# A change to a kernel

A Trainium2 kernel in raw Bass. Each change is traced through the code before it is run; then its result is given, and at the end why.

## The inputs

From the reference program:

~~~python
kernel_name = 'mk_conv_attn_hybrid_d2_conv_nchw512_r4_4c7895'
~~~

The reference program's inputs, by name, type and shape:

~~~text
x: float32 [4, 128, 16, 16]
L0_conv_wq: float32 [16, 128]
L0_conv_bq: float32 [16]
L0_conv_wk: float32 [16, 128]
L0_conv_bk: float32 [16]
L0_conv_wv: float32 [128, 128]
L0_conv_bv: float32 [128]
L0_conv_gamma: float32 [1]
L1_attn_Wk: float32 [128, 128]
L1_attn_Wq: float32 [128, 128]
L1_attn_Wv: float32 [128, 128]
L1_ffn_gate_w: float32 [8, 128]
L1_ffn_w1: float32 [8, 512, 128]
L1_ffn_b1: float32 [8, 512]
L1_ffn_w2: float32 [8, 128, 512]
L1_ffn_b2: float32 [8, 128]
~~~

## The kernel

This version passes the check below. Parts that the changes do not touch are left out, as marked.

~~~python
import numpy as np
import concourse.bass as bass
from concourse import mybir
from concourse.alu_op_type import AluOpType as ALU
from contextlib import ExitStack
B, C, H, W = 4, 128, 16, 16
TOK = H * W
T = B * TOK
HALF = T // 2
NHALF = T // HALF
C8 = C // 8
QK = 2 * C8
HEADS, DK = 8, 16
E, HID = 8, 512
MT = HID // 128
# ... lines 16 to 24 left out
def hybrid_program(nc, x_in, convw, convb, bv, gamma, attw, gate, w1, w2, b1, b2, consts, out):
# ... lines 26 to 28 left out
    comb_rows_dram = nc.dram_tensor("comb_rows", (NHALF, E, HALF), f32, kind="Internal").ap()
    with ExitStack() as ctx:
        def sb(name, shape, dt=f32):
            return ctx.enter_context(nc.sbuf_tensor(name, shape, dt))
        def sem(name):
            return ctx.enter_context(nc.semaphore(name))
        cst = sb("cst", [128, CONSTS])
        ident, avg, cen = cst[:, ID0:ID0 + 128], cst[:, AVG0:AVG0 + 128], cst[:, CEN0:CEN0 + 128]
        ones_par = cst[:, ONE0:ONE0 + 64].rearrange("p (g c) -> p g c", g=2)
# ... lines 38 to 59 left out
        sq = sb("sq", [128, T])
# ... lines 61 to 66 left out
        S = room[:, 2048:4096].rearrange("p (q w k v) -> p q w k v", q=WQ, w=W4, k=K8)
# ... lines 68 to 80 left out
        comb = sb("comb", [128, NHALF, TILES, E])
# ... lines 82 to 91 left out
        pairs = sb("pairs", [128, 2, 4, TOK])
# ... lines 93 to 103 left out
        PS = ctx.enter_context(nc.psum_tensor("PS", [128, 8, 512], f32))
        x_in_s = [sem(f"x_in{p}") for p in range(NHALF)]
        nv_ready, powers = sem("nv_ready"), sem("powers")
        convb_in, bv_in, czero, tzero = sem("convb_in"), sem("bv_in"), sem("czero"), sem("tzero")
        convw_in, attw_in, cst_in = sem("convw_in"), sem("attw_in"), sem("cst_in")
        w1_in, w2_in = [sem(f"w1_in{e}") for e in range(E)], [sem(f"w2_in{s}") for s in range(2)]
        w1h_ready, w1l_ready = sem("w1h_ready"), sem("w1l_ready")
        gamma_in, share_ready, spin_ready = sem("gamma_in"), sem("share_ready"), sem("spin_ready")
        proj_done, cq_ready, ck_ready = sem("proj_done"), sem("cq_ready"), sem("ck_ready")
        vT_done, vT_ready, energy_done = sem("vT_done"), sem("vT_ready"), sem("energy_done")
        cmax_ready, shifted, exp_ready = sem("cmax_ready"), sem("shifted"), sem("exp_ready")
        csum_ready, crcp_ready, A_ready = sem("csum_ready"), sem("crcp_ready"), sem("A_ready")
        last_A_ready = sem("last_A_ready")
        conv_done, t1_ready = sem("conv_done"), sem("t1_ready")
# ... lines 118 to 124 stand in the diff
        nmT_done, nmT_ready = sem("nmT_done"), sem("nmT_ready")
        score_done, prob_ready, paired, pv_done = sem("score_done"), sem("prob_ready"), sem("paired"), sem("pv_done")
        sums_done = sem("sums_done")
        rcp_ready, att_ready, t2_ready = sem("rcp_ready"), sem("att_ready"), sem("t2_ready")
        logits_done, x2h_ready, x2l_ready = sem("logits_done"), sem("x2h_ready"), sem("x2l_ready")
        gstep, gap_ready, gexp_ready, comb_ready = sem("gstep"), sem("gap_ready"), sem("gexp_ready"), sem("comb_ready")
        onehot_ready, gsum_ready, grcp_ready = sem("onehot_ready"), sem("gsum_ready"), sem("grcp_ready")
        combT_done, combT_ready, comb_out = sem("combT_done"), sem("combT_ready"), sem("comb_out")
        combB_in = [sem(f"combB_in{e}") for e in range(E)]
        w2h_ready, w2l_ready = sem("w2h_ready"), sem("w2l_ready")
        g_high = {name: sem(f"g_high_{name}") for name in ("act", "dve")}
        g_low = sem("g_low")
        up_done, gelu_done, down_done = sem("up_done"), sem("gelu_done"), sem("down_done")
        part_ready, acc_done, out_sent = sem("part_ready"), sem("acc_done"), sem("out_sent")
        block = ctx.enter_context(nc.Block())
        def cols(p):
            return slice(p * HALF, (p + 1) * HALF)
        RAW_BANKS = [((4, 5), (6, 7)), ((2, 3), (4, 5)), ((6, 7), (2, 3)), ((4, 5), (6, 7))]
        SCORE_BANKS = [[(0, 1), (2, 3)], [(0, 1), (4, 5)], [(2, 3), (0, 1)], [(4, 5), (2, 3)]] + 4 * [[(4, 5), (6, 7)]]
        PV_BANK = [6, 0, 4, 4]
        SUM_BANK = [7, 1, 5, 5]
        PAIRED = [True, True, True, False, True, True, True, True]
        NMT_BANK = [((0, 0), (0, TOK)), ((2, 0), (3, 0))]
        VISITS = NHALF * E
        LAGS = [1] * 9 + [2, 3, 4, 2, 3, 4] + [5, 2, 3, 4] * 2 + [5, 2] + [3] * (MT * VISITS - 25)
        STEPS = MT * VISITS
# ... lines 151 to 175 stand in the diff
            p = c.start // HALF
            return tiles[p][g][rows, c.start - p * HALF:c.stop - p * HALF]
        def probs_of(u):
            return (first_probs if u < 2 else shared_probs)[:, u % 2]
        def norm_tiles(n):
# ... lines 181 to 187 stand in the diff
        def weigh_visit(n):
            for k in range(VISITS):
                if n == MT * k + WEIGH_LAG - 2 * (k > E):
                    return k
            return None
        @block.sync
        def _(sp):
            for p in range(NHALF):
                sp.dma_start(x_sb[:, cols(p)], x_in[:, cols(p)]).then_inc(x_in_s[p], 16)
# ... lines 197 to 204 left out
            def comb_everywhere(p, part):
                if part == 0:
                    sp.wait_ge(combT_ready, p + 1)
                    sp.dma_start(comb_rows_dram[p], combT[:, cols(p)]).then_inc(comb_out, 16)
                    sp.wait_ge(comb_out, 16 * (p + 1))
                for e in range(E)[part * E // 2:(part + 1) * E // 2]:
                    if p:
                        sp.wait_ge(part_ready, e + 1)
# ... lines 213 to 216 left out
            for n in range(2):
                half = slice(n * E // 2, (n + 1) * E // 2)
                sp.dma_start(w2_sb[:, half, :], w2[:, half, :]).then_inc(w2_in[n], 16)
            for p in range(NHALF):
                comb_everywhere(p, 0)
                comb_everywhere(p, 1)
            for p in range(NHALF):
                sp.wait_ge(acc_done, E * (p + 1))
                sp.dma_start(out[:, cols(p)], t2[:, cols(p)]).then_inc(out_sent, 16)
            sp.wait_ge(out_sent, 16 * NHALF)
        @block.gpsimd
        def _(pool):
# ... lines 229 to 231 left out
            for p in range(NHALF):
# ... lines 233 to 243 left out
            def low_weights2(e):
                pool.wait_ge(w2h_ready, W2_ORDER.index(e) + 1)
                if e == W2_ORDER[0]:
                    pool.wait_ge(pv_done, 4)
                    pool.wait_ge(sums_done, 4)
                nc.gpsimd.tensor_tensor(w2l[e][:, :], w2_sb[:, e, :], w2h[e][:, :].bitcast(f32), ALU.subtract)\
                    .then_inc(w2l_ready, 1)
            def pair(u, s):
                j = slice(2 * s, 2 * s + 2)
                pool.wait_ge(prob_ready, 2 * u + s + 1)
                if u >= 2:
                    pool.wait_ge(sums_done, u - 1)
                nc.gpsimd.tensor_tensor(pairs[:, u % 2, j, :], probs_of(u)[:, j, 0, :], probs_of(u)[:, j, 1, :],
                                        ALU.add).then_inc(paired, 1)
            def accumulate(k, s, p):
                pool.wait_ge(part_ready, k + 1)
                if not (isinstance(k, int) and k == 0):
                    pool.wait_ge(acc_done, k)
                nc.gpsimd.tensor_tensor(t2[:, cols(p)], t2[:, cols(p)], part[:, s, :], ALU.add).then_inc(acc_done, 1)
            def rstd(n):
                pool.wait_ge(nv_ready, n + 1)
                if n >= 2:
                    pool.wait_ge(spread_done, n - 1)
                k = len(norm_tiles(n))
                nc.gpsimd.tensor_tensor(ny[:, n % 2, 0:k], nv[:, n % 2, 0:k], half_power[:, 0:k], ALU.pow)\
                    .then_inc(rstd_ready, 1)
            def gate_exp(p):
                pool.wait_ge(gap_ready, p + 1)
                nc.gpsimd.tensor_tensor(g_exp[:, :], euler[:, :], g_gap[:, :], ALU.pow).then_inc(gexp_ready, 1)
            pool.wait_ge(powers, 1)
# ... lines 274 to 286 stand in the diff
            rstd(4)
            for n in range(STEPS):
                for p in range(NHALF):
                    if n == GATING[p] + G_EXP:
                        gate_exp(p)
                if n == NORM + 2:
                    rstd(5)
                if n in SCORES:
                    for s in range(2):
                        pair(SCORES[n], s)
# ... lines 297 to 303 left out
        def _(act):
# ... lines 305 to 311 left out
            for p in range(NHALF):
                act.wait_ge(proj_done, p + 1)
                pair = slice(2 * p, 2 * p + 2)
# ... lines 315 to 323 left out
            def norm_square(n):
                c = NORM_COLS[n]
                act.wait_ge(centered, n + 1)
                nc.scalar.activation(sq[:, c], PS[:, CEN_BANK[n], 0:c.stop - c.start], ACT.Square).then_inc(sq_ready, 1)
            def norm_dev(n):
                c = NORM_COLS[n]
                nc.scalar.activation(dev[:, c], PS[:, CEN_BANK[n], 0:c.stop - c.start], ACT.Copy).then_inc(dev_ready, 1)
            def high_weights(e):
                act.wait_ge(w1_in[e], 16)
                nc.scalar.activation(w1h[e][:, :], w1raw[e][:, :], ACT.Copy).then_inc(w1h_ready, 1)
            def high_weights2(e):
                act.wait_ge(w2_in[e // (E // 2)], 16)
                act.wait_ge(w1l_ready, e + 1)
                nc.scalar.activation(w2h[e][:, :], w2_sb[:, e, :], ACT.Copy).then_inc(w2h_ready, 1)
            def high_gelu(n):
                act.wait_ge(gelu_done, n + 1)
                act.wait_ge(down_done, n - GR + 1)
                nc.scalar.activation(Gh[:, n % GR, :], G[:, n % GR, :], ACT.Copy)\
                    .then_inc(g_high["act"], 1)
            def heads_out(n, src, c):
                g = n // 2
                if n % 2 == 0:
                    nc.scalar.activation(part_of(kT, g, slice(None), c), src, ACT.Copy).then_inc(act_kq_ready, 1)
                else:
                    nc.scalar.activation(part_of(qT, g, slice(None), c), src, ACT.Identity, bias=row16).then_inc(act_kq_ready, 1)
            def first_heads(n):
# ... lines 350 to 356 stand in the diff
                act.wait_ge(qkv_done, 8 + n + 1)
                heads_out(n, PS[:, KQ_BANK[n], :], cols(1))
            def values_out(p):
                act.wait_ge(v_done, p + 1)
                act.wait_ge(vzero, 2 * (p + 1))
                dst = vpad[p][:, :, :, :].rearrange("p t h c -> p (t h c)")\
                    .rearrange("p (th r) -> p th r", r=64)
                src = PS[:, V_BANK[p], :].rearrange("p (th r) -> p th r", r=32)
                for par in range(2):
                    nc.scalar.activation(dst[:, :, 48 * par:48 * par + DK], src[:, :, DK * par:DK * (par + 1)], ACT.Copy)\
                        .then_inc(v_ready, 1)
            def exps(u, s):
                banks = SCORE_BANKS[u][s]
                act.wait_ge(score_done, 2 * u + s + 1)
                if u >= 4:
                    act.wait_ge(pv_done, u - 1)
                    act.wait_ge(sums_done, u - 1)
                nc.scalar.activation(probs_of(u)[:, 2 * s:2 * s + 2, :, :].rearrange("p a b c -> p (a b c)"),
                                     PS[:, banks[0]:banks[-1] + 1, :].rearrange("p a b -> p (a b)"), ACT.Exp,
                                     scale=DK ** -0.5).then_inc(prob_ready, 1)
            def gelu(n):
# ... lines 378 to 387 stand in the diff
                act.wait_ge(vT_done, i + 1)
                nc.scalar.activation(vT[:, 4 * i:4 * i + 4, :].rearrange("p a c -> p (a c)"), PS[:, 4 + i, :], ACT.Copy)\
                    .then_inc(vT_ready, 1)
            conv_exp(0)
            conv_exp(1)
            high_weights(0)
# ... lines 394 to 399 left out
            for n in range(2):
                norm_square(n)
            for n in range(2):
                norm_dev(n)
            norm_square(2)
            norm_dev(2)
# ... lines 406 to 416 stand in the diff
            norm_square(3)
            norm_dev(3)
            norm_square(4)
            norm_dev(4)
            other_heads(0)
            load_table(ACT.Gelu)
            other_heads(1)
            for n in range(STEPS):
                if n in SCORES:
                    for s in range(2):
                        exps(SCORES[n], s)
# ... lines 428 to 430 left out
                if n == VALUES_AT:
                    values_out(1)
                if n >= ACT_HIGH:
# ... lines 434 to 436 left out
                if n == NORM:
# ... lines 438 to 440 left out
        def _(dve):
# ... lines 442 to 446 left out
            for p in range(NHALF):
                dve.wait_ge(proj_done, p + 1)
                pair = slice(2 * p, 2 * p + 2)
                nc.vector.tensor_scalar(cq[32:32 + C8, pair, :, :, 1].rearrange("c b w h -> c (b w h)"),
                                        PS[96:96 + C8, p, :], convb_sb[96:96 + C8, 0:1], None, ALU.add).then_inc(cq_ready, 1)
                nc.vector.tensor_scalar(ck[0:C8, pair, :], PS[0:C8, p, 0:TOK].rearrange("c (b n) -> c b n", b=2),
                                        convb_sb[0:C8, 0:1], None, ALU.add).then_inc(ck_ready, 1)
# ... lines 454 to 461 left out
            def sums(q):
                dve.wait_ge(exp_ready, q + 1)
                nc.vector.tensor_reduce(csum[:, q], A[:, q * W4:(q + 1) * W4, :, :], AX.X, ALU.add)\
                    .then_inc(csum_ready, 1)
                dve.wait_ge(csum_ready, q + 1)
                nc.vector.reciprocal(crcp[:, q], csum[:, q]).then_inc(crcp_ready, 1)
# ... lines 468 to 474 left out
            sums(0)
            shift(2)
            sums(1)
            shift(3)
            sums(2)
            sums(3)
# ... lines 481 to 483 left out
            def conv_add(n):
# ... lines 485 to 489 left out
                nc.vector.scalar_tensor_tensor(
                    t1[:, c].rearrange("p (b n) -> p b n", b=k), PS[:, 4 + b:4 + b + k, 0:TOK],
                    gamma_sb[:, 0:1], x_sb[:, c].rearrange("p (b n) -> p b n", b=k),
                    ALU.mult, ALU.add).then_inc(t1_ready, 1)
# ... lines 494 to 498 left out
            def norm_variance(n):
                dve.wait_ge(var_done, n + 1)
                if n >= 2:
                    dve.wait_ge(rstd_ready, n - 1)
                k = len(norm_tiles(n))
                nc.vector.tensor_scalar(nv[:, n % 2, 0:k], PS[:, VAR_BANK[n], 0:k], EPS, None, ALU.add)\
                    .then_inc(nv_ready, 1)
            def norm_out(n):
                dve.wait_ge(dev_ready, n + 1)
                dve.wait_ge(spread_done, n + 1)
                c = NORM_COLS[n]
                nc.vector.tensor_tensor(xn[:, c], dev[:, c], PS[:, VAR_BANK[n], 0:c.stop - c.start],
                                        ALU.mult).then_inc(xn_ready, 1)
            def heads_out(n):
                g = n // 2
                dve.wait_ge(qkv_done, n + 1)
                src, c = PS[:, FIRST_KQ[n], 0:TOK], NORM_COLS[0]
                if n % 2 == 0:
                    nc.vector.tensor_copy(part_of(kT, g, slice(None), c), src).then_inc(dve_kq_ready, 1)
                else:
                    nc.vector.tensor_scalar(part_of(qT, g, slice(None), c), src, row16, None, ALU.add).then_inc(dve_kq_ready, 1)
# ... lines 520 to 531 left out
            def image_max_rows(b):
                tok = slice(b * TOK, (b + 1) * TOK)
                for g in range(2):
                    bank, c = NMT_BANK[b][g]
                    dve.wait_ge(nmT_done, 2 * b + (2 if b == 0 else g + 1))
                    nc.vector.tensor_tensor(part_of(kT, g, slice(None), tok), part_of(kT, g, slice(None), tok), PS[:, bank, c:c + TOK], ALU.add)\
                        .then_inc(nmT_ready, 1)
            def max_rows():
                for g in range(2):
# ... lines 541 to 552 stand in the diff
                nc.vector.reciprocal(att[:, b % 2, :], PS[:, SUM_BANK[b], 0:TOK]).then_inc(rcp_ready, 1)
                dve.wait_ge(rcp_ready, b + 1)
                dve.wait_ge(pv_done, 2 * (b + 1))
                nc.vector.tensor_tensor(att[:, b % 2, :], PS[:, PV_BANK[b], 0:TOK], att[:, b % 2, :], ALU.mult)\
                    .then_inc(att_ready, 1)
                dve.wait_ge(att_ready, b + 1)
                nc.vector.tensor_tensor(t2[:, tok], t1[:, tok], att[:, b % 2, :], ALU.add).then_inc(t2_ready, 1)
            def high_x2(n):
                c = NORM_COLS[n]
                dve.wait_ge(xn_ready, n)
# ... lines 563 to 570 left out
            def top_logits(p):
                dve.wait_ge(logits_done, p + 1)
                for t in range(TILES):
                    last = nc.vector.max(g_top[:, t, :], PS[:, GATE_BANK[p], t * E:(t + 1) * E])
                then(last)
            def top_experts(p):
                for t in range(TILES):
                    last = nc.vector.max_index(g_at[:, t, :], g_top[:, t, :], PS[:, GATE_BANK[p], t * E:(t + 1) * E])
                then(last)
# ... lines 580 to 584 left out
            def top_weights(p):
                dve.wait_ge(gexp_ready, p + 1)
                dve.wait_ge(onehot_ready, 2 * (p + 1))
                nc.vector.tensor_scalar(g_sum[:, :], g_exp[:, :], 1.0, None, ALU.add).then_inc(gsum_ready, 1)
# ... lines 589 to 591 left out
                then(nc.vector.tensor_tensor(g_oh1[:, :, :], g_oh1[:, :, :], g_oh2[:, :, :], ALU.add))
# ... lines 593 to 595 left out
            def comb_rows(p):
                dve.wait_ge(combT_done, p + 1)
                nc.vector.tensor_copy(combT[:, cols(p)], PS[0:E, GATE_BANK[p], :]).then_inc(combT_ready, 1)
            def high_gelu(n):
                dve.wait_ge(gelu_done, n + 1)
                if n == SPLIT0:
                    dve.wait_ge(pv_done, 4)
                    dve.wait_ge(sums_done, 4)
                if n >= SPLIT0 + GR:
                    dve.wait_ge(down_done, n - GR + 1)
                nc.vector.tensor_copy(Gh[:, n % GR, :], G[:, n % GR, :]).then_inc(g_high["dve"], 1)
            def low_gelu(n):
                dve.wait_ge(g_high[high_engine(n)], high_count(n))
                nc.vector.tensor_tensor(Gl[:, n % GR, :], G[:, n % GR, :], Gh[:, n % GR, :].bitcast(f32), ALU.subtract)\
                    .then_inc(g_low, 1)
            def weigh(k):
                dve.wait_ge(down_done, MT * (k + 1))
                dve.wait_ge(combB_in[k % E], 16 * (k // E + 1))
                if k >= 2:
                    dve.wait_ge(acc_done, k - 1)
                nc.vector.scalar_tensor_tensor(part[:, k % 2, :], PS[:, Y_BANK[k % 2], :], b2_sb[:, k % E:k % E + 1],
                                               combB[:, k % E, :], ALU.add, ALU.mult).then_inc(part_ready, 1)
            for n in range(3):
                conv_add(n)
# ... lines 620 to 625 stand in the diff
            dve.wait_ge(vzero, 2)
# ... lines 627 to 633 stand in the diff
            raw_max(2, 1)
# ... lines 635 to 642 stand in the diff
            norm_variance(4)
            for n in range(3, 5):
                norm_out(n)
                high_x2(n)
            for n in range(3, 5):
                low_x2(n)
            for n in range(STEPS):
# ... lines 650 to 655 left out
                if n == NORM + 1:
                    norm_variance(5)
                if n == NORM + 3:
# ... lines 659 to 664 left out
                for p in range(NHALF):
                    g = n - GATING[p]
                    if g == G_LOGITS:
                        top_logits(p)
                    if g == G_ORDER:
                        top_experts(p)
                    if g == G_WEIGHTS:
# ... lines 672 to 680 stand in the diff
            dve.wait_ge(acc_done, VISITS - 1)
            nc.vector.tensor_tensor(t2[:, cols(1)], t2[:, cols(1)], part[:, (VISITS - 1) % 2, :], ALU.add).then_inc(acc_done, 1)
        @block.tensor
        def _(pe):
            mm = nc.tensor.matmul
            def turn(count, bank=6):
                for _ in range(count):
                    mm(PS[:, bank, :], spin[:, 0:128], spin, start=True, stop=True)
# ... lines 689 to 691 left out
            for p in range(NHALF):
                pe.wait_ge(x_in_s[p], 16)
                x2 = x_sb[:, cols(p)].rearrange("c (b g n) -> c g b n", b=2, g=K2N)
                for g in range(K2N):
                    mm(PS[64 + 32 * g:64 + 32 * g + C8, p, :].rearrange("c (b w h) -> c b w h", b=2, w=W),
                       convw_sb[:, 0:C8], x_sb[:, cols(p)].rearrange("c (b h w) -> c b w h", b=2, h=H),
                       start=True, stop=True)
                for g in range(K2N):
                    last = mm(PS[32 * g:32 * g + C8, p, 0:TOK].rearrange("c (b n) -> c b n", b=2), convw_sb[:, C8:QK],
                              x2[:, g], start=True, stop=True)
                last.then_inc(proj_done, 1)
            def energy(q):
                if q == 0:
                    pe.wait_ge(cq_ready, 2 * NHALF)
                    pe.wait_ge(ck_ready, 2 * NHALF)
                for w in range(W4):
                    for b in range(B):
                        last = mm(PS[32 * b:32 * (b + 1), q, w * K8 * W:(w + 1) * K8 * W],
                                  cq[:, b, W4 * q + w, :, :].rearrange("c h k -> c (h k)"), ck[:, b, :],
                                  start=True, stop=True)
                last.then_inc(energy_done, 1)
            x_k = x_sb[:, :].rearrange("c (n k) -> c k n", k=K8)
            def conv_values(i):
                for k in range(4 * i, 4 * i + 4):
                    last = mm(PS[:, 4 + i, (k % 4) * C:(k % 4 + 1) * C], x_k[:, k, :], convw_sb[:, QK:QK + C],
                              start=False, stop=True, skip_group_check=True)
                    if k % 4 == 1:
                        turn(1)
                last.then_inc(vT_done, 1)
            def conv_bias(i):
# ... lines 722 to 724 left out
                mm(PS[:, 4 + i, :].rearrange("p (a c) -> p a c", c=C), share[:, :],
                   bv_sb[:, :].unsqueeze(1).broadcast_to([128, 4, C]), start=True, stop=False, skip_group_check=True)
            def conv_apply(g):
# ... lines 728 to 732 left out
                for k in range(K8):
                    for b in range(B):
                        rows = slice(32 * b, 32 * (b + 1))
                        last = mm(PS[:, 4 + b, g * 128:(g + 1) * 128], vT[rows, k, :],
                                  A[rows, 8 * g:8 * (g + 1), k, :], start=(k == 0), stop=(k == K8 - 1))
                        if g and k == K8 - 1:
                            last.then_inc(conv_done, 1)
            def norm_center(n):
                c = NORM_COLS[n]
                if n < 3:
                    pe.wait_ge(t1_ready, n + 1)
                else:
                    pe.wait_ge(t2_ready, (1, 2, 4)[n - 3])
                mm(PS[:, CEN_BANK[n], 0:c.stop - c.start], cen, (t1 if n < 3 else t2)[:, c], start=True, stop=True)\
# ... lines 747 to 754 stand in the diff
                last.then_inc(var_done, 1)
# ... lines 756 to 768 stand in the diff
                mm(PS[:, FIRST_KQ[n], 0:TOK], attw_sb[:, w * 128:(w + 1) * 128], xn[:, 0:TOK], start=True, stop=True)\
                    .then_inc(qkv_done, 1)
# ... lines 771 to 779 stand in the diff
                    .then_inc(qkv_done, 1)
            def project_other(n):
                w = 2 * (n % 2) + n // 2
                mm(PS[:, KQ_BANK[n], :], attw_sb[:, w * 128:(w + 1) * 128], xn[:, cols(1)], start=True, stop=True)\
                    .then_inc(qkv_done, 1)
            def project_half(n, i):
                if n == 0 and i == 0:
                    pe.wait_ge(other_xn, 1)
                w, c = 2 * (n % 2) + n // 2, HALF + i * TOK
                last = mm(PS[:, KQ_BANK[n], i * TOK:(i + 1) * TOK], attw_sb[:, w * 128:(w + 1) * 128],
                          xn[:, c:c + TOK], start=True, stop=True)
                if i:
                    last.then_inc(qkv_done, 1)
            def warm(stage, count, n=HID):
                pe.wait_ge(w1h_ready, 1)
# ... lines 795 to 801 stand in the diff
                              attw_sb[:, 512:640], start=True, stop=True)
                last.then_inc(v_done, 1)
            def head_rows(j):
                return slice(32 * j, 32 * j + 32)
            def raw_scores(t):
                b = t // 2
# ... lines 808 to 817 stand in the diff
                    for j in range(4):
                        last = mm(PS[:, RAW_BANKS[t][j // 2][j % 2], g * TOK:(g + 1) * TOK],
                                  part_of(kT, g, head_rows(j), slice(t * 128, (t + 1) * 128)),
                                  part_of(qT, g, head_rows(j), slice(b * TOK, (b + 1) * TOK)), start=True, stop=True)
                        if g and j % 2:
                            last.then_inc(raw_done, 1)
# ... lines 824 to 830 stand in the diff
                for j in range(4):
                    last = mm(PS[:, 4 + j, 0:TOK], part_of(kT, g, head_rows(j), slice(t * 128, (t + 1) * 128)),
                              part_of(qT, g, head_rows(j), slice(b * TOK, (b + 1) * TOK)), start=True, stop=True)
                last.then_inc(raw_done, 1)
            def image_max_transpose(b):
                pe.wait_ge(max_ready, 4 * (b + 1))
                if b:
                    pe.wait_ge(prob_ready, 2)
                else:
                    pe.wait_ge(v_ready, 2)
                for g in range(2):
                    bank, c = NMT_BANK[b][g]
                    for t in range(2):
                        last = nc.tensor.transpose(PS[:, bank, c + t * 128:c + (t + 1) * 128],
                                                   nmx[0][:, g, 2 * b + t, :], ident)
                    last.then_inc(nmT_done, 1)
            def max_transpose():
                pe.wait_ge(max_ready, 4 * TILES)
                for g in range(2):
                    for t in range(TILES):
                        last = nc.tensor.transpose(PS[:, 4 + g, t * 128:(t + 1) * 128], nmx[1][:, g, t, :], ident)
# ... lines 852 to 859 stand in the diff
                if u == 1 and s == 0:
                    pe.wait_ge(prob_ready, 1)
                if u == 1 and s == 1:
                    pe.wait_ge(max_ready, 4 * 2 - 1)
                if u == 2 and s == 0:
                    pe.wait_ge(prob_ready, 3)
                if u == 3 and s == 0:
                    pe.wait_ge(prob_ready, 5)
                tok = slice(b * TOK, (b + 1) * TOK)
                for mt in range(2):
                    m = slice(b * TOK + mt * 128, b * TOK + (mt + 1) * 128)
                    for a, bank in enumerate(SCORE_BANKS[u][s]):
                        rows = head_rows(2 * s + a)
                        last = mm(PS[:, bank, mt * TOK:(mt + 1) * TOK], part_of(qT, g, rows, m), part_of(kT, g, rows, tok),
                                  start=True, stop=True)
                last.then_inc(score_done, 1)
            def scores_of_four(u):
                b, g = u // 2, u % 2
                pe.wait_ge(nmT_ready, 6)
                pe.wait_ge(prob_ready, 2 * u)
                if u == 6:
                    pe.wait_ge(t2_ready, 3)
                tok = slice(b * TOK, (b + 1) * TOK)
                for mt in range(2):
                    m = slice(b * TOK + mt * 128, b * TOK + (mt + 1) * 128)
                    for j in range(4):
                        last = mm(PS[:, 4 + j, mt * TOK:(mt + 1) * TOK], part_of(qT, g, head_rows(j), m),
                                  part_of(kT, g, head_rows(j), tok), start=True, stop=True)
                        if mt and j % 2:
                            last.then_inc(score_done, 1)
            def values(u):
                b, g = u // 2, u % 2
                pe.wait_ge(prob_ready, 2 * u + 2)
# ... lines 893 to 896 left out
                for mt in range(2):
                    for j in range(4):
                        last = mm(PS[head_rows(j), PV_BANK[b], 0:TOK], vpad[b // 2][:, 2 * (b % 2) + mt, 2 * j + g, :],
                                  probs_of(u)[:, j, mt, :], start=(g == 0 and mt == 0), stop=(g == 1 and mt == 1),
                                  skip_group_check=True)
                last.then_inc(pv_done, 1)
# ... lines 903 to 911 stand in the diff
                    pe.wait_ge(prob_ready, 4 * b + 4)
                for mt in range(1 if PAIRED[u] else 2):
                    for j in range(4):
                        addend = pairs[:, u % 2, j, :] if PAIRED[u] else probs_of(u)[:, j, mt, :]
# ... lines 916 to 921 stand in the diff
                    last = mm(PS[:, GATE_BANK[p], t * E:(t + 1) * E], xn[:, p * HALF + t * 128:p * HALF + (t + 1) * 128],
                              gate_sb[:, :], start=True, stop=True)
                last.then_inc(logits_done, 1)
            def comb_rows(p):
                pe.wait_ge(comb_ready, p + 1)
                for t in range(TILES):
                    last = nc.tensor.transpose(PS[0:E, GATE_BANK[p], t * 128:(t + 1) * 128], comb[:, p, t, :], ident)
                last.then_inc(combT_done, 1)
            def up(n):
                e, p, m = n // MT % E, n // (MT * E), n % MT
                if m == 0 and p == 0:
                    pe.wait_ge(w1l_ready, e + 1)
                if n >= 2:
                    pe.wait_ge(gelu_done, n - 1)
                if n % (MT * E) == 0:
                    pe.wait_ge(x2h_ready, p + 2)
                o, ms = PS[:, U_BANK[n % 2], :], slice(m * 128, (m + 1) * 128)
                mm(o, w1h[e][:, ms], x2h[:, cols(p)], start=True, stop=False)
                mm(o, w1l[e][:, ms], x2h[:, cols(p)], start=False, stop=False)
                if n % (MT * E) == 0:
                    pe.wait_ge(x2l_ready, p + 2)
                mm(o, w1h[e][:, ms], x2l[:, cols(p)], start=False, stop=True).then_inc(up_done, 1)
            def down(n):
                k, m = n // MT, n % MT
                e = k % E
                if m == 0:
                    if k in (0, E // 2):
                        pe.wait_ge(w2_in[k // (E // 2)], 16)
                    if k >= 2:
# ... lines 951 to 958 stand in the diff
                if m == 0:
                    pe.wait_ge(w2l_ready, W2_ORDER.index(e) + 1)
# ... lines 961 to 967 stand in the diff
                conv_bias(i)
            for q in range(WQ):
                energy(q)
                turn(1)
            for i in range(2):
                conv_values(i)
# ... lines 974 to 977 left out
            pe.wait_ge(cst_in, 64)
            warm(0, 2)
            norm_center(0)
            norm_center(1)
            norm_var(0)
            norm_center(2)
# ... lines 984 to 1004 stand in the diff
                for s in range(2):
                    scores(u, s)
            image_max_transpose(1)
            values(0)
            scores(2, 0)
            scores(2, 1)
            sums(0)
            scores(3, 0)
            scores(3, 1)
            sums(1)
# ... lines 1015 to 1041 stand in the diff
                    project_v(1)
                for p in range(NHALF):
                    g = n - GATING[p]
                    if g == G_LOGITS:
                        logits(p)
                    if g == G_ROWS:
# ... lines 1048 to 1061 stand in the diff
                down(n)
def kernel(**inputs):
    import concourse.bacc as bacc
    from concourse.bass_utils import run_bass_kernel_spmd
    a = {k: np.asarray(v) for k, v in inputs.items()}
    def by_parity(w):
        w = w.reshape(C, HEADS // 2, 2, DK).transpose(0, 2, 1, 3)
# ... lines 1069 to 1100 left out
~~~

## The check

Each version is built for the chip and then run in the instruction-level simulator with its race detector on. The run must end, and the outputs must be finite and agree with the reference within bounds. A version can fail by a data race, a semaphore race, a deadlock, NaN or inf, wrong values, a read of memory that it has not written, or a refusal by the build. The simulator fills memory that was never written with NaN and refuses most reads of bytes that still belong to an earlier tile.

## Change 1, to the kernel above

~~~diff
--- before.py
+++ after.py
@@ -118,7 +118,7 @@
         table_loaded = sem("table_loaded")
         centered, dev_ready, sq_ready = sem("centered"), sem("dev_ready"), sem("sq_ready")
         var_done, spread_done, rstd_ready, xn_ready = sem("var_done"), sem("spread_done"), sem("rstd_ready"), sem("xn_ready")
-        spread_out, other_xn, unit2_paired = sem("spread_out"), sem("other_xn"), sem("unit2_paired")
+        spread_out, other_xn = sem("spread_out"), sem("other_xn")
         qkv_done, act_kq_ready, dve_kq_ready = sem("qkv_done"), sem("act_kq_ready"), sem("dve_kq_ready")
         v_done, v_ready, vzero = sem("v_done"), sem("v_ready"), sem("vzero")
         raw_done, max_ready = sem("raw_done"), sem("max_ready")
@@ -151,25 +151,30 @@
         WEIGH_LAG = 9
         NORM_COLS = 2 * [slice(0, TOK), slice(TOK, HALF), slice(HALF, T)]
         CEN_BANK = [0, 1, 2, 2, 3, 4]
-        VAR_BANK = [3, 5, 1, 6, 7, 5]
-        FIRST_KQ, SECOND_KQ = (6, 7, 4, 1), ((0, 0), (0, TOK), (1, 0), (1, TOK))
+        VAR_BANK = [3, 5, 4, 6, 7, 5]
+        OTHER_SPREAD_BANK = 2
+        FIRST_KQ, SECOND_KQ = (6, 7, 5, 1), ((0, 0), (0, TOK), (1, 0), (1, TOK))
         KQ_BANK = (4, 5, 6, 7)
-        V_BANK = [0, 4]
+        V_BANK = [0, 2]
         WARM_BANK = [3, 4, 0, 1]
         U_BANK, Y_BANK, GATE_BANK = (0, 1), (2, 3), (3, 4)
         GATING = [0, 32]
         RAW0, RAW_STEPS, NORM = 2, 8, 27
         SCORES, ATTENDS = {11: 4, 15: 5, 19: 6, 23: 7}, {16: 2, 24: 3}
+        LATE_SCORES = (19,)
         HEADS_AT = {0: (2, 3)}
-        VALUES_AT = 1
+        VALUES_AT = 10
         G_LOGITS, G_ORDER, G_EXP, G_WEIGHTS, G_ROWS = 0, 1, 2, 2, 4
         SPLIT0, ACT_HIGH = 3 * MT, 24
+        SPLIT = [n for n in range(SPLIT0, STEPS) if n not in (17, 18)]
         HIGH_W2 = {n: e for n, e in enumerate(W2_ORDER)}
         LOW_W2 = {n + 1: e for n, e in enumerate(W2_ORDER)}
         def high_engine(n):
             return "dve" if n < ACT_HIGH else "act"
         def high_count(n):
-            return sum(high_engine(k) == high_engine(n) for k in range(SPLIT0, n + 1))
+            return sum(high_engine(k) == high_engine(n) for k in SPLIT if k <= n)
+        def split_count(n):
+            return sum(k <= n for k in SPLIT)
         def downs(n):
             return range(max(0, n - LAGS[n - 1]) if n else 0, n + 1 - LAGS[n])
         def part_of(tiles, g, rows, c):
@@ -181,7 +186,7 @@
             cols = NORM_COLS[n]
             return range(cols.start // 128, cols.stop // 128)
         def paired_by(u, s):
-            return 2 * sum(PAIRED[k] and k != 2 for k in range(u)) + s + 1
+            return 2 * sum(PAIRED[:u]) + s + 1
         def raw_slot(n):
             r = n - RAW0
             return (TILES + r // 2, r % 2) if 0 <= r < RAW_STEPS else None
@@ -274,13 +279,13 @@
             rstd(0)
             rstd(1)
             for e in range(E):
-                if e == 4:
+                if e == 1:
                     rstd(2)
-                if e == 5:
+                if e == 7:
                     pool.wait_ge(spread_out, 1)
                     nc.gpsimd.tensor_tensor(xn[:, cols(1)], dev[:, cols(1)], sq[:, cols(1)], ALU.mult).then_inc(other_xn, 1)
                 low_weights(e)
-            for u in range(2):
+            for u in range(3):
                 for s in range(2):
                     pair(u, s)
             rstd(3)
@@ -350,7 +355,7 @@
                 act.wait_ge(qkv_done, n + 1)
                 heads_out(n, PS[:, FIRST_KQ[n], 0:TOK], NORM_COLS[0])
             def second_heads(n):
-                act.wait_ge(qkv_done, 6 if n < 2 else 8)
+                act.wait_ge(qkv_done, 4 + n + 1)
                 bank, c = SECOND_KQ[n]
                 heads_out(n, PS[:, bank, c:c + TOK], NORM_COLS[1])
             def other_heads(n):
@@ -378,10 +383,10 @@
                 c = MT * (n // MT % E) + n % MT
                 act.wait_ge(up_done, n + 1)
                 k = n - GR
-                if 0 <= k < SPLIT0:
+                if k in SPLIT:
+                    act.wait_ge(g_low, split_count(k))
+                elif k >= 0:
                     act.wait_ge(down_done, k + 1)
-                if k >= SPLIT0:
-                    act.wait_ge(g_low, k - SPLIT0 + 1)
                 nc.scalar.activation(G[:, n % GR, :], PS[:, U_BANK[n % 2], :], ACT.Gelu, bias=b1_sb[:, c:c + 1])\
                     .then_inc(gelu_done, 1)
             def conv_values_out(i):
@@ -406,11 +411,12 @@
             act.wait_ge(cst_in, 64)
             for n in range(2):
                 first_heads(n)
-            for n in range(4):
+            second_heads(0)
+            act.wait_ge(spread_done, 3)
+            nc.scalar.activation(sq[:, cols(1)], PS[:, OTHER_SPREAD_BANK, :], ACT.Copy).then_inc(spread_out, 1)
+            for n in range(1, 4):
                 second_heads(n)
             values_out(0)
-            act.wait_ge(spread_done, 3)
-            nc.scalar.activation(sq[:, cols(1)], PS[:, VAR_BANK[2], :], ACT.Copy).then_inc(spread_out, 1)
             for u in range(4):
                 for s in range(2):
                     exps(u, s)
@@ -541,12 +547,6 @@
                     dve.wait_ge(nmT_done, 4 + g + 1)
                     nc.vector.tensor_tensor(part_of(kT, g, slice(None), cols(1)), part_of(kT, g, slice(None), cols(1)), PS[:, 4 + g, :], ALU.add)\
                         .then_inc(nmT_ready, 1)
-            def pair_unit2(s):
-                j = slice(2 * s, 2 * s + 2)
-                dve.wait_ge(prob_ready, 2 * 2 + s + 1)
-                dve.wait_ge(sums_done, 1)
-                nc.vector.tensor_tensor(pairs[:, 0, j, :], probs_of(2)[:, j, 0, :], probs_of(2)[:, j, 1, :], ALU.add)\
-                    .then_inc(unit2_paired, 1)
             def attend(b):
                 tok = slice(b * TOK, (b + 1) * TOK)
                 dve.wait_ge(sums_done, 2 * (b + 1))
@@ -620,6 +620,7 @@
             norm_variance(0)
             norm_variance(1)
             norm_out(0)
+            norm_variance(2)
             norm_out(1)
             for n in range(2, 4):
                 heads_out(n)
@@ -627,7 +628,6 @@
             raw_max(0, 0)
             raw_max(0, 1)
             raw_max(1, 0)
-            norm_variance(2)
             raw_max(1, 1)
             raw_max(2, 0)
             image_max_rows(0)
@@ -635,8 +635,6 @@
             raw_max(3, 0)
             raw_max(3, 1)
             image_max_rows(1)
-            for s in range(2):
-                pair_unit2(s)
             attend(0)
             attend(1)
             norm_variance(3)
@@ -672,9 +670,9 @@
                         top_weights(p)
                     if g == G_ROWS:
                         comb_rows(p)
-                if SPLIT0 <= n < ACT_HIGH:
+                if n in SPLIT and n < ACT_HIGH:
                     high_gelu(n)
-                if n >= SPLIT0:
+                if n in SPLIT:
                     low_gelu(n)
             weigh(VISITS - 1)
             dve.wait_ge(part_ready, VISITS)
@@ -747,8 +745,6 @@
                     .then_inc(centered, 1)
             def norm_var(n):
                 pe.wait_ge(sq_ready, n + 1)
-                if n == 2:
-                    pe.wait_ge(act_kq_ready, 6)
                 for j, t in enumerate(norm_tiles(n)):
                     last = mm(PS[:, VAR_BANK[n], j:j + 1], sq[:, t * 128:(t + 1) * 128], avg[:, 0:1],
                               start=True, stop=True)
@@ -756,13 +752,15 @@
             def norm_spread(n):
                 pe.wait_ge(rstd_ready, n + 1)
                 for j in range(len(norm_tiles(n))):
-                    last = nc.tensor.transpose(PS[:, VAR_BANK[n], j * 128:(j + 1) * 128],
+                    last = nc.tensor.transpose(PS[:, OTHER_SPREAD_BANK if n == 2 else VAR_BANK[n], j * 128:(j + 1) * 128],
                                                ny[:, n % 2, j:j + 1].broadcast_to([128, 128]), ident)
                 last.then_inc(spread_done, 1)
             def project_first(n):
                 if n == 0:
                     pe.wait_ge(xn_ready, 1)
                     pe.wait_ge(t1_ready, 3)
+                if n == 2:
+                    pe.wait_ge(xn_ready, 2)
                 if n == 3:
                     pe.wait_ge(dev_ready, 2)
                 w = 2 * (n % 2) + n // 2
@@ -771,9 +769,12 @@
             def project_second(n):
                 if n == 0:
                     pe.wait_ge(xn_ready, 2)
-                    pe.wait_ge(dev_ready, 1)
                 if n == 2:
                     pe.wait_ge(dve_kq_ready, 2)
+                if n == 1:
+                    pe.wait_ge(act_kq_ready, 3)
+                if n == 3:
+                    pe.wait_ge(act_kq_ready, 5)
                 w = 2 * (n % 2) + n // 2
                 bank, c = SECOND_KQ[n]
                 mm(PS[:, bank, c:c + TOK], attw_sb[:, w * 128:(w + 1) * 128], xn[:, TOK:HALF], start=True, stop=True)\
@@ -795,7 +796,10 @@
                 for _ in range(count):
                     mm(PS[:, WARM_BANK[stage], 0:n], w1h[0][:, 0:128], w1h[0][:, 0:n], start=True, stop=True)
             def project_v(p):
-                pe.wait_ge(act_kq_ready, 7 if p else 4)
+                if p:
+                    pe.wait_ge(part_ready, 1)
+                else:
+                    pe.wait_ge(act_kq_ready, 6)
                 for t in range(TILES):
                     last = mm(PS[:, V_BANK[p], t * 128:(t + 1) * 128],
                               xn[:, p * HALF + t * 128:p * HALF + (t + 1) * 128],
@@ -808,10 +812,11 @@
                 if t == 0:
                     pe.wait_ge(act_kq_ready, 2)
                     pe.wait_ge(dve_kq_ready, 2)
+                    pe.wait_ge(nv_ready, 3)
                 else:
                     pe.wait_ge(max_ready, 2 * t - 1)
                 if t == 1:
-                    pe.wait_ge(dev_ready, 3)
+                    pe.wait_ge(spread_out, 1)
                 if t == 2:
                     pe.wait_ge(act_kq_ready, 6)
                 for g in range(2):
@@ -824,7 +829,6 @@
             def raw_heads(t, g):
                 if t == TILES and g == 0:
                     pe.wait_ge(act_kq_ready, 10)
-                    pe.wait_ge(v_ready, 2 * NHALF)
                 else:
                     pe.wait_ge(max_ready, 2 * t + g)
                 b = t // 2
@@ -852,8 +856,6 @@
                     last.then_inc(nmT_done, 1)
             def scores(u, s):
                 b, g = u // 2, u % 2
-                if u == 0 and s == 0:
-                    pe.wait_ge(spread_out, 1)
                 if u == 0 and s == 1:
                     pe.wait_ge(max_ready, 6)
                 pe.wait_ge(nmT_ready, 2 * (b + 1))
@@ -903,9 +905,7 @@
             def sums(u):
                 b, g = u // 2, u % 2
                 pe.wait_ge(prob_ready, 2 * u + 2)
-                if u == 2:
-                    pe.wait_ge(unit2_paired, 2)
-                elif PAIRED[u]:
+                if PAIRED[u]:
                     pe.wait_ge(paired, paired_by(u, 1))
                 if g == 0 and b >= 2:
                     pe.wait_ge(t2_ready, b)
@@ -916,6 +916,15 @@
                         last = mm(PS[head_rows(j), SUM_BANK[b], 0:TOK], ones_par[:, g, :], addend,
                                   start=(g == 0 and mt == 0), stop=(g == 1), skip_group_check=True)
                 last.then_inc(sums_done, 1)
+            def sums_of_two(u, s):
+                b, g = u // 2, u % 2
+                pe.wait_ge(prob_ready, 2 * u + s + 1)
+                for mt in range(2):
+                    for j in range(2 * s, 2 * s + 2):
+                        last = mm(PS[head_rows(j), SUM_BANK[b], 0:TOK], ones_par[:, g, :], probs_of(u)[:, j, mt, :],
+                                  start=False, stop=True, skip_group_check=True)
+                if s:
+                    last.then_inc(sums_done, 1)
             def logits(p):
                 pe.wait_ge(xn_ready, 4 + p)
                 for t in range(TILES):
@@ -951,8 +960,10 @@
                         pe.wait_ge(part_ready, k - 1)
                     if k == 1:
                         pe.wait_ge(combT_ready, 1)
+                    if k == 2:
+                        pe.wait_ge(v_ready, 2 * NHALF)
                 y, ms = PS[:, Y_BANK[k % 2], :], slice(m * 128, (m + 1) * 128)
-                if n < SPLIT0:
+                if n not in SPLIT:
                     pe.wait_ge(gelu_done, n + 1)
                     mm(y, w2_sb[:, e, ms], G[:, n % GR, :], start=(m == 0), stop=(m == MT - 1)).then_inc(down_done, 1)
                     return
@@ -961,7 +972,7 @@
                 pe.wait_ge(g_high[high_engine(n)], high_count(n))
                 mm(y, w2h[e][:, ms], Gh[:, n % GR, :], start=(m == 0), stop=False)
                 mm(y, w2l[e][:, ms], Gh[:, n % GR, :], start=False, stop=False)
-                pe.wait_ge(g_low, n - SPLIT0 + 1)
+                pe.wait_ge(g_low, split_count(n))
                 mm(y, w2h[e][:, ms], Gl[:, n % GR, :], start=False, stop=(m == MT - 1)).then_inc(down_done, 1)
             turn(1)
             for i in range(2):
@@ -984,21 +995,20 @@
             norm_var(1)
             warm(1, 1)
             norm_spread(0)
-            warm(1, 1)
+            norm_var(2)
             norm_spread(1)
             pe.wait_ge(attw_in, 16)
             for n in range(4):
                 project_first(n)
             project_second(0)
+            raw_scores(0)
+            norm_spread(2)
             project_second(1)
-            raw_scores(0)
+            raw_scores(1)
             project_second(2)
             project_second(3)
-            raw_scores(1)
-            norm_var(2)
             project_v(0)
             raw_scores(2)
-            norm_spread(2)
             image_max_transpose(0)
             raw_scores(3)
             for u in range(2):
@@ -1015,27 +1025,30 @@
             values(1)
             sums(2)
             values(2)
-            sums(3)
+            sums_of_two(3, 0)
+            sums_of_two(3, 1)
             values(3)
             norm_center(3)
             project_half(0, 0)
             norm_center(4)
             norm_var(3)
+            project_half(0, 1)
             norm_var(4)
-            project_half(0, 1)
             norm_spread(3)
             project_half(1, 0)
             norm_spread(4)
             project_half(1, 1)
-            warm(3, 3)
+            warm(3, 1)
             for n in range(STEPS):
                 if raw_slot(n):
                     raw_heads(*raw_slot(n))
+                if n in SCORES and n not in LATE_SCORES:
+                    scores_of_four(SCORES[n])
+                up(n)
+                if n in LATE_SCORES:
+                    scores_of_four(SCORES[n])
                 if n == RAW0 + RAW_STEPS:
                     max_transpose()
-                if n in SCORES:
-                    scores_of_four(SCORES[n])
-                up(n)
                 for h in HEADS_AT.get(n, ()):
                     project_other(h)
                 if n == VALUES_AT:
@@ -1048,14 +1061,14 @@
                         comb_rows(p)
                 if n == NORM:
                     norm_center(5)
+                if n == NORM + 1:
+                    norm_var(5)
                 for d in downs(n):
                     down(d)
                 if n in ATTENDS:
                     for u in (2 * ATTENDS[n], 2 * ATTENDS[n] + 1):
                         sums(u)
                         values(u)
-                if n == NORM + 1:
-                    norm_var(5)
                 if n == NORM + 2:
                     norm_spread(5)
             for n in range(STEPS - LAGS[-1], STEPS):
~~~

### Trace

**1. Hunks in order.**
- Sems: `unit2_paired` is dropped.
- Tables: `VAR_BANK[2]` 1→4; `OTHER_SPREAD_BANK = 2`; `FIRST_KQ[2]` 4→5; `V_BANK[1]` 4→2; `LATE_SCORES`; `VALUES_AT` 1→10; `SPLIT` omits steps 17 and 18; new `high_count` and `split_count`.
- `paired_by` counts every paired unit.
- Pool: `rstd(2)` at e=1, the `xn` multiply at e=7, `pair` for units 0..2.
- ACT: `second_heads` waits `4 + n + 1`; `gelu` ring waits; the spread copy moves between `second_heads(0)` and `(1)`.
- DVE: `pair_unit2` goes; `norm_variance(2)` is earlier; gelu splits follow `SPLIT`.
- PE: changed waits in `norm_var`, `project_first`, `project_second`, `project_v`, `raw_scores`, `raw_heads`, `scores`, `sums`, `down`; new `sums_of_two`; new issue order.

**2. Bank 4 for variance 2.** Could conv data still be read there? `norm_center(2)` waits `t1_ready` 3, so every `conv_add` has read banks 4..7. The remaining `warm(1,1)` writes bank 4 earlier on the same PE queue, and matmuls complete in program order by the Trainium skill's TensorE page. `norm_variance(2)` reads bank 4 and raises `nv_ready` to 3. The next PE writer is `raw_scores(0)` (banks 4..7), which now has `pe.wait_ge(nv_ready, 3)`.

**3. Bank 5 for FIRST_KQ[2].** `norm_spread(1)` fills bank 5 and `norm_out(1)` reads it. `project_first(2)` waits `xn_ready` 2, raised by that reader. DVE's `heads_out(2)` then reads bank 5, and `raw_scores(0)` waits `dve_kq_ready` 2.

**4. Bank 2 for spread 2.** The earlier reader is ACT: `norm_square(2)`, `norm_dev(2)`. `norm_spread(2)` waits only `rstd_ready` 3, which covers the square (sq_ready 3, var_done 3, nv_ready 3). What covers `norm_dev(2)`, now that `dev_ready` 3 is removed? PE passes `raw_scores(0)` first, with `act_kq_ready` 2, raised by `first_heads(1)`, issued after `norm_dev(2)` on ACT. The Trainium skill's PSUM page calls the ScalarE queue strict FIFO, and an engine-attached increment fires at completion. `norm_dev(2)` is therefore finished. The next writer of bank 2, `raw_scores(1)`, waits `spread_out` 1.

**5. The dropped `dev_ready` 1 in `project_second(0)`.** Bank 0 was read by `norm_dev(0)`. `xn_ready` 2 comes from `norm_out(1)`, which waited `dev_ready` 2. Covered.

**6. Second heads.** The order is second(0), raw(0), spread(2), second(1), raw(1), second(2), second(3), v(0).
- second(1) shares bank 0 with ACT's read of second(0): `act_kq_ready` 3 = two first heads plus that one.
- second(2) in bank 1: `dve_kq_ready` 2 covers `FIRST_KQ[3]`.
- second(3) in bank 1: `act_kq_ready` 5.
- `project_v(0)` in bank 0: 6.

ACT's waits are 5, 6, 7, 8, matching PE's increments. Is there a cycle at the copy? ACT waits `spread_done` 3 after second_heads(0); PE reaches `norm_spread(2)` without needing anything later from ACT. Pool's `rstd(2)` needs `nv_ready` 3 and `spread_done` 1, both earlier. No cycle.

**7. norm_variance(2) placement.** It writes nv slot 0 and waits `rstd_ready` 1, so `rstd(0)` has read it. PE issues `norm_var(2)` before `norm_spread(1)`, so DVE can get past it to `norm_out(1)`.

**8. `scores(0,0)` without `spread_out`.** It writes banks 0 and 1. Bank 1's last reader is the second heads, covered by `act_kq_ready` 6 before `raw_scores(2)`; bank 0's is `image_max_rows(0)`, covered by `nmT_ready` 2.

**9. Pairs and sums.** Pool raises `paired` to 6 over units 0..2; `paired_by` gives 2, 4, 6, and for unit 4, 8, which matches `SCORES` starting at unit 4. `pair(2, s)` overwrites pairs slot 0 after `sums_done` 1, and PE issues `sums(0)` before it needs `paired` 6. `exps(4)` waits `sums_done` 3, after the pair read. `sums_of_two(3, s)` waits `prob_ready` 7 then 8, reads heads 0,1 then 2,3, and accumulates on bank 1 that `sums(2)` started. It increments `sums_done` once, giving 4.

**10. `project_v(1)` at step 10 in bank 2, a Y bank.** `downs`: n=8 gives down 7; n=9, 10, 11 give none; n=12 gives 8, 9, 10. Visit 0 ended at down 3, and `part_ready` 1 says `weigh(0)` has read bank 2. `down(8)` (k=2, m=0) waits `v_ready` 4, so ACT has read V. Could PE stall for ever? `weigh(0)` is due at DVE step 9; its comb row comes from step 4 and SP has no wait on later PE work for p=0. `values(4)` runs at step 16, after that `v_ready` wait. `raw_heads(4,0)` no longer overlaps V in bank 4, and `act_kq_ready` 10 frees banks 4..7.

**11. SPLIT.** DVE splits 12..16 and 19..23 (10 increments), ACT 24 onward; `high_count` and `split_count` skip 17 and 18 likewise. Down 15..18 are issued at n=20. Steps 17 and 18 take full `w2_sb` against `G`, m=1 and 2 of visit 4, inside the group that down 16 starts and down 19 stops. `w2_in[1]` is awaited at down 16 (k=4), and the w2l wait also falls on m=0. Slot reuse: `gelu(17+GR)` waits `down_done` 18. PE's up(20), before those downs, needs no gelu past 18, so that would block only with GR=1. GR's value is left out, but the unchanged schedule already needs more: up(16) wants gelu 14 with downs through 10 issued.

**12. Moved PE work.** `max_transpose` follows `up(10)` and still precedes scores at 11. `scores_of_four(6)` follows `up(19)`; ACT's `exps(6)` needs it, while `up(19)` needs gelu 17 only. `norm_var(5)` before down(25) needs ACT's step 27; through n=27 downs reach 24. ACT's high gelu at 27 wants down 27−GR, which the GR of at least 4 from step 11 satisfies. Swapping `norm_var(4)` with `project_half(0,1)` touches banks 7 and 4, with unchanged waits. `warm(3,1)` only repeats fewer times.

**13. Weighing.** No unordered pair, count mismatch or cycle was found in the printed lines. The riskiest access is `norm_spread(2)` over bank 2, closed by `act_kq_ready` 2 in `raw_scores(0)` with ACT's FIFO order. Next is `project_v(1)` in a Y bank, closed by `part_ready` 1 and `v_ready` 4. The forecast is a pass; the residue is in the left-out step lines.

Verdict before the run: it passes the check (chance of passing: 82 in 100).

### Result

The version passed the check.

## Why change 1 passed

A near version failed with a data race:

~~~text
PsumBankConflict: PSUM bank conflict (core 0): DVE READ(PS) and the earlier PE WRITE(PS) both use PSUM bank 0, partitions 0-31, and nothing orders them: the earlier instruction is PE instruction #184 and engine DVE is only synchronized with PE instructions through #182.
Prior Instruction I-1372 :  PE Matmult wait:S[xn_ready]>=2 out=[dt.float32@PS_set:[[4096, 128], [1, 256]]] in=[dt.float32@xn_set+256:[[1024, 128], [1, 256]], dt.float32@attw_sb_set:[[640, 128], [1, 128]]] start_tensor_calc=True stop_tensor_calc=True tile_size=(128, 128) tile_position=(0, 0)  update:S[qkv_done]++1
[cut]
~~~

From that version to this one:

~~~diff
--- before.py
+++ after.py
@@ -154,5 +154,5 @@
         VAR_BANK = [3, 5, 4, 6, 7, 5]
         OTHER_SPREAD_BANK = 2
-        FIRST_KQ, SECOND_KQ = (6, 7, 0, 1), ((0, 0), (0, TOK), (1, 0), (1, TOK))
+        FIRST_KQ, SECOND_KQ = (6, 7, 5, 1), ((0, 0), (0, TOK), (1, 0), (1, TOK))
         KQ_BANK = (4, 5, 6, 7)
         V_BANK = [0, 2]
@@ -760,6 +760,8 @@
                     pe.wait_ge(xn_ready, 1)
                     pe.wait_ge(t1_ready, 3)
-                if n >= 2:
-                    pe.wait_ge(dev_ready, n - 1)
+                if n == 2:
+                    pe.wait_ge(xn_ready, 2)
+                if n == 3:
+                    pe.wait_ge(dev_ready, 2)
                 w = 2 * (n % 2) + n // 2
                 mm(PS[:, FIRST_KQ[n], 0:TOK], attw_sb[:, w * 128:(w + 1) * 128], xn[:, 0:TOK], start=True, stop=True)\
~~~

The place most easily broken is bank 5, the new home of `FIRST_KQ[2]`. It holds `norm_spread(1)`'s output until DVE's `norm_out(1)` reads it. `project_first(2)` now waits `xn_ready` 2, which that reader raises. DVE's `heads_out(2)` reads the result, and the next writer of the bank, `raw_scores(0)`, waits `dve_kq_ready` 2.

In the near version `FIRST_KQ[2]` was 0, the bank of `SECOND_KQ[0]`. The PE matmul in the message waits `xn_ready` 2, reads `xn` from column 256 and writes PS at offset 0: that is `project_second(0)`. The DVE read is likely `heads_out(2)`, which waits `qkv_done` 3. #182 is then `project_first(2)` and #184 lies two matmuls on. No printed wait in `project_second(0)` made PE hold until DVE had read bank 0. The old `dev_ready` wait protected only ACT's earlier reads. Moving the head to bank 5 removes the shared bank, and the `xn_ready` wait makes bank 5 free to write.

The deciding rule, that a PE write and a DVE read of one PSUM bank and quadrant must be ordered, is in the message and on the Trainium skill's PSUM page. The near version on a chip: not run.

The trace in hindsight. The forecast was right. Step 3 decided it: it traced bank 5 through `norm_out(1)`, `xn_ready` 2, `heads_out(2)` and `dve_kq_ready` 2, the spot where the near version differed. The recounts hold: `paired` 2, 4, 6, 8; downs 8, 9, 10 at n=12 and 15 to 18 at n=20; ten DVE splits.

Step 11 rested on the unprinted GR, for which it inferred at least 4. Steps 10 and 12 leaned on unprinted ACT step lines, and step 10 also on the unprinted part of `values`. The pass settles those doubts for the simulator only.

To carry over. When a PSUM result is moved to another bank, list the bank's previous reader and its next writer, and check that a wait orders each of them against the new write and the new read.
